# A change to a kernel

A Trainium2 kernel in raw Bass. Each change is traced through the code before it is run; then its result is given, and at the end why.

## The inputs

From the reference program:

~~~python
kernel_name = 'mk_perceiver_d2_seqx_r2_e4c3b0'
~~~

The reference program's inputs, by name, type and shape:

~~~text
x: float32 [1, 512, 512]
ctx_1024: float32 [1, 8192, 512]
mask_BxS2_bk0: bool [1, 8192]
mask_Bx1xSxS2_ik1: int32 [1, 1, 512, 8192]
L0_xattn_Wq: float32 [512, 512]
L0_xattn_bq: float32 [512]
L0_xattn_Wkv: float32 [1024, 512]
L0_xattn_bkv: float32 [1024]
L0_xattn_qn_w: float32 [32]
L0_xattn_qn_b: float32 [32]
L0_xattn_kn_w: float32 [32]
L0_xattn_kn_b: float32 [32]
L0_xattn_Wo: float32 [512, 512]
L0_xattn_bo: float32 [512]
L0_attn_w_qkv: float32 [512, 1536]
L0_attn_b_qkv: float32 [1536]
L0_attn_w_out: float32 [512, 512]
L0_attn_b_out: float32 [512]
L0_ffn_router: float32 [512, 8]
L0_ffn_W1: float32 [8, 512, 2048]
L0_ffn_W2: float32 [8, 2048, 512]
L1_xattn_Wq: float32 [512, 512]
L1_xattn_bq: float32 [512]
L1_xattn_Wk: float32 [512, 512]
L1_xattn_bk: float32 [512]
L1_xattn_Wv: float32 [512, 512]
L1_xattn_bv: float32 [512]
L1_xattn_Wo: float32 [512, 512]
L1_xattn_bo: float32 [512]
L1_attn_cantor_coords: float32 [1024]
L1_attn_Wq: float32 [512, 512]
L1_attn_Wk: float32 [512, 512]
L1_attn_Wv: float32 [512, 512]
L1_attn_Wo: float32 [512, 512]
L1_attn_bo: float32 [512]
L1_ffn_Wg: float32 [512, 8]
L1_ffn_W1: float32 [8, 512, 1024]
L1_ffn_W2: float32 [8, 1024, 512]
~~~

## The kernel

This version passes the check below. Parts that the changes do not touch are left out, as marked.

~~~python
from contextlib import ExitStack
import numpy as np
import concourse.bass as bass
from concourse import mybir
F32 = mybir.dt.float32
F32R = mybir.dt.float32r
BF16 = mybir.dt.bfloat16
I32 = mybir.dt.int32
U8 = mybir.dt.uint8
ALU = mybir.AluOpType
ACT = mybir.ActivationFunctionType
AX = mybir.AxisListType.X
S = 512
# ... lines 14 to 21 left out
class Queue:
    def __init__(self, sem):
        self.sem, self.n, self.items, self.seen = sem, 0, [], {}
    def wait(self, *toks):
        for tok in toks:
            if tok is None:
                continue
            if isinstance(tok, list):
                self.wait(*tok)
                continue
            sem, val = tok
            if self.seen.get(sem.num, 0) < val:
                self.seen[sem.num] = val
                self.items.append(lambda e, sem=sem, val=val: e.wait_ge(sem, val))
    def own(self):
        if self.n:
            self.wait((self.sem, self.n))
    def run(self, f):
        self.items.append(f)
    def sig(self, f):
        self.n += 1
        sem = self.sem
        self.items.append(lambda e: f(e).then_inc(sem, 1))
        return (sem, self.n)
    def dma(self, chan, out, in_):
# ... lines 47 to 49 left out
        self.items.append(lambda e: e.dma_start(out, in_).then_inc(sem, 16))
        return (sem, chan.n)
class PoolQueue(Queue):
    def sig(self, f):
        self.own()
        return Queue.sig(self, f)
def program(nc, A, upto=6):
    ctx = ExitStack()
    with ctx:
# ... lines 59 to 74 left out
        PS = ctx.enter_context(nc.psum_tensor("PS", [128, 8, 512], F32))
        def sem(name):
            return ctx.enter_context(nc.semaphore(name))
        PE, AC, DV, SP = (Queue(sem(n)) for n in ("s_pe", "s_act", "s_dve", "s_sp"))
# ... lines 79 to 91 left out
        def count_of(count_ap, count_tok):
            regs = {}
            for q in queues:
                q.wait(count_tok)
                q.own()
# ... lines 97 to 102 left out
        def repeat(regs, body):
            saved = [(q.sem, q.n, q.seen, q.items) for q in queues]
            banks, rings = list(fb), dict(ring)
# ... lines 106 to 153 left out
        X = at("X", 0, [128, 4, S])
# ... lines 155 to 160 left out
        fb = [[] for _ in range(8)]
        def dv_chain(*ops):
            for f in ops:
                DV.own()
# ... lines 165 to 167 left out
        def rsqrt(v, y, n, eps, mult=1.0, q=None, tmp=None):
# ... lines 169 to 175 left out
            for _ in range(3):
# ... lines 177 to 182 left out
                else:
                    ops.append(lambda e: e.scalar_tensor_tensor(out=y, in0=b, scalar=1.5, in1=y, op0=ALU.add, op1=ALU.mult))
            for f in ops:
                q.own()
                tok = q.sig(f)
            return tok
        BS = small("BS", [128, 4, 6])
        MV = small("MV", [128, 4, 2])
        RS = small("RS", [128, 4])
        def stats(t):
            DV.own()
            return DV.sig(lambda e: e.bn_stats(BS[:, t, :], X[:, t, :]))
        def norm_scale(tx, q):
            DV.wait(tx)
            for t in range(4):
                tb = DV.sig(lambda e, t=t: e.bn_aggr(MV[:, t, :], BS[:, t, :]))
            q.wait(tb)
            return rsqrt(MV[:, :, 1], RS[:, :], 4, 1e-5, 1.0, q, RT)
        def layernorm(XN, tr, free):
            DV.wait(tr, free)
            return [DV.sig(lambda e, t=t: e.tensor_scalar(XN[:, t, :], X[:, t, :], MV[:, t, 0:1], RS[:, t:t + 1],
                                                          ALU.subtract, ALU.mult)) for t in range(4)]
        def transposed(XN, txn, XH, XL, banks, free):
            PE.wait(t_cf)
            out = []
            for k in range(4):
# ... lines 209 to 214 left out
                th = AC.sig(lambda e, k=k: e.activation(XH[:, k, :], PS[:, banks[k], :], ACT.Copy))
# ... lines 216 to 219 left out
                out.append(tl)
            return out
        def split(src, hi, lo, tsrc, free=None, eng=None):
            AC.wait(tsrc, free)
            th = AC.sig(lambda e: e.activation(hi, src, ACT.Copy))
# ... lines 225 to 305 left out
        def centered(raw, hi, lo, banks, tok, later=False):
# ... lines 307 to 333 left out
        def out_weights(w, b, to, free, got):
# ... lines 335 to 341 left out
            def part(k):
                AC.wait(got["w"])
                th = AC.sig(lambda e: e.activation(hi[:, k, :], raw[:, k, :], ACT.Copy))
                DV.wait(th, got["w"])
                got["wo"].append(DV.sig(lambda e: e.tensor_tensor(lo[:, k, :], raw[:, k, :], hi[:, k, :].bitcast(F32), ALU.subtract)))
                if b is not None:
                    DV.wait(got["b"])
                    DV.sig(lambda e: e.tensor_tensor(X[:, k, :], X[:, k, :], BO[:], ALU.add))
            return [load] + [lambda k=k: part(k) for k in range(4)]
        def attend(first, nch, steps, goal, start, scores, turned, stat, flag, side, between=(), before=0, every=1,
# ... lines 352 to 356 left out
            st = {"n": 0, "banks": 2, "free": [list(fb[4]) + start, list(fb[5]) + start]}
            pt_free = [list(start) for _ in PT]
            pa_free = [list(start) for _ in PA]
            exps, pa_tok, mb_free, m_tok, row_tok, e_tok, out = {}, {}, [None], {}, {}, {}, {}
            acc = {"o": list(fb[6]) + start, "l": list(fb[7]) + start}
            def slot():
                if parts[0] == nch * NH and st["banks"] == 2:
                    st["free"] += [list(fb[i]) for i in range(4)]
# ... lines 365 to 369 left out
            def maxima(h):
                g, i = divmod(h, 4)
                mx = MX[:, i, 0:nmx].rearrange("p (t k) -> p t k", t=4)
                DV.own()
# ... lines 374 to 397 left out
            def max_rows(g):
# ... lines 399 to 406 left out
                tok = AC.sig(lambda e: e.activation(MROW[:], PS[0:16, bank, :], ACT.Copy))
# ... lines 408 to 424 left out
            def add_pair(G, i):
# ... lines 426 to 429 left out
                pt_free[r0].append(tok)
                pt_free[r1].append(tok)
            def products(G):
# ... lines 433 to 438 left out
                for i in range(4):
                    r = (4 * G + i) % len(PT)
                    tok = PE.sig(lambda e, i=i, r=r: e.matmul(
                        PS[32 * i:32 * i + 32, 6, q0:q1], stat(4 * g + i, jj), PT[r][:, q0 - s0:q1 - s0],
                        start=jj == 0, stop=jj == NJ - 1, tile_position=(0, 32 * i), skip_group_check=True))
# ... lines 444 to 446 left out
            def totals(G):
# ... lines 448 to 454 left out
                for i in range(4):
# ... lines 456 to 461 left out
                    tok = PE.sig(lambda e, i=i, src=src: e.matmul(
                        PS[32 * i:32 * i + 32, 7, q0:q1], ONE[:, 0:32], src[:, q0 - s0:q1 - s0],
                        start=jj == (1 if pairs else 0), stop=last, tile_position=(0, 32 * i), skip_group_check=True))
                    if pairs:
                        pa_free[a] = [tok]
                    else:
                        pt_free[r].append(tok)
                if last:
                    finish("l", g, tok)
            def finish(which, g, tok):
                bank, dst = (6, OS) if which == "o" else (7, LR)
                if first:
                    AC.wait(tok, start if g == 0 else None)
                    f = 1.0 if flag is None else flag
                    tok = AC.sig(lambda e: e.activation(dst[:, g, :], PS[:, bank, :], ACT.Copy, scale=f))
                else:
# ... lines 478 to 480 left out
                    DV.own()
# ... lines 482 to 484 left out
            def rescale(g):
                DV.wait(e_tok[g], ring.get("eb"))
                s, bank = slot()
                for i in range(4):
                    h, q = 4 * g + i, 32 * i
                    DV.wait(ring.get("eb"))
                    DV.own()
# ... lines 492 to 500 left out
                DV.own()
# ... lines 502 to 505 left out
            def normal(g, c):
                DV.wait(out["o", g], out["l", g], ring.get("rec"))
                DV.own()
                tok = dv_chain(lambda e: e.reciprocal(REC[:, c], LR[:, g, c]),
                               lambda e: e.tensor_tensor(REC[:, c], REC[:, c], OS[:, g, c], ALU.mult))
                def rest():
                    out.setdefault(g, []).append(split(REC[:, c], OTH[g][:, c], OTL[g][:, c], tok))
                return rest
            parts, heads, pend = [0], [0], []
            def do_part():
                h, c = divmod(parts[0], nch)
                scores(h, c)
                parts[0] += 1
                if c == nch - 1:
                    maxima(h)
                    if h % 4 == 3:
                        pend.append([h // 4, 2])
            def due():
                if pend:
                    pend[0][1] -= 1
                    if pend[0][1] <= 0:
                        max_rows(pend.pop(0)[0])
            between = list(between)
            for _ in range(before):
                between.pop(0)()
            k = 0
            while parts[0] < min(goal(-1), nch * NH):
                do_part()
                if between and k % every == 0:
                    between.pop(0)()
                if k % 2:
                    due()
                side(-1000 + k)
                k += 1
            for f in between:
                f()
            while pend:
                due()
            NG = 4 * NJ
            later, lag = [], 3 if pairs else 1
            for G in range(NG + lag + 1):
                want = min(goal(G), nch * NH)
                m = max(0, want - parts[0])
                cut = [(m * i + 3) // 4 for i in range(5)]
                def some(i):
                    for _ in range(cut[i], cut[i + 1]):
                        do_part()
                if G < NG:
                    one(G, 0)
                some(0)
                if G < NG:
                    one(G, 1)
                some(1)
                if 1 <= G <= NG:
                    products(G - 1)
                if G < NG:
                    one(G, 2)
                some(2)
                if G < NG:
                    one(G, 3)
                some(3)
                for f in later:
                    f()
                later = []
                if pairs and G < NG and G % 2:
                    for i in range(4):
                        add_pair(G, i)
                if pairs and G >= 3 and G % 2 == 0 and (G - 3) // 2 < NG // 2:
                    totals(G - 3)
                if not pairs and 1 <= G <= NG:
                    totals(G - 1)
                due()
                for g in range(3):
                    d = G - NJ * (g + 1) - lag
                    w = 64 if pairs else 128
                    if 0 <= d < 512 // w:
                        later.append(normal(g, slice(w * d, w * d + w)))
                side(G)
            for t in range(4):
                later.append(normal(3, slice(128 * t, 128 * t + 128)))
                if t:
                    later.pop(0)()
            later.pop(0)()
            for i, b in enumerate((4, 5, 0, 1, 2, 3)[:st["banks"]]):
                fb[b] = st["free"][i]
            fb[6], fb[7] = acc["o"], acc["l"]
            return out
# ... lines 593 to 615 stand in the diff
               at("WORC", Z + 72 * KB, [128, 4, S]))
        def cross(first, tqs, tkd, tvs, mk, tmk, tr4, start, flag, side, between=(), tiles_after=0, add=None, end=None, before=0, every=1):
            ks_free, ks_tok, kp_free, kp_tok = [None] * 3, {}, [None] * 2, {}
            def gate():
                for q in (DV, AC, PO):
                    q.wait(start)
            def load_stack(h):
                r = h % 3
                SP.wait(ks_free[r], tkd, start if h < 3 else None)
                for n, hl in enumerate((0, 1, 0)):
                    tok = SP.dma(chan(f"ks{r}"), KS[r][32 * n:32 * n + 32, :], KD[hl, 32 * h:32 * h + 32, :])
                ks_tok[h] = tok
            def load_tiles(c):
                r, g, k0 = c % 2, c // 4, 512 * (c % 4)
                SP.wait(kp_free[r], start if c < 2 else None)
                for n, hl in enumerate((0, 1, 0)):
                    SP.dma(chan(f"kp{r}"), KP[r][32 * n:32 * n + 32, :, :],
                           KD[hl, 128 * g:128 * g + 128, k0:k0 + 512].rearrange("(h d) n -> d h n", d=HD))
                kp_tok[c] = SP.dma(chan(f"kp{r}"), KP[r][96:100, :, :], R4[:, k0:k0 + 512].unsqueeze(1).broadcast_to([4, 4, 512]))
            def scores(h, c):
                n = 8 * h + c
                t, half = divmod(c, 2)
                b = 2 * (n % 2)
                PE.wait(tqs, ks_tok[h], fb[b], fb[b + 1])
                for i in range(2):
                    k0 = 1024 * half + 512 * i
                    tok = PE.sig(lambda e, i=i, k0=k0: e.matmul(
                        PS[:, b + i, :], QS[0:96, h, 128 * t:128 * t + 128], KS[h % 3][:, k0:k0 + 512],
                        start=True, stop=True))
                DV.wait(tok, tmk, ring.get(("jk", n % 2)))
                ps = PS[:, b:b + 2, :].rearrange("p a n -> p (a n)")
                ring["jk", n % 2] = dt = DV.sig(lambda e: e.tensor_tensor_reduce(
                    JK[n % 2][:], ps, mk(t, half), 1.0, -3e38, ALU.add, ALU.max, MX[:, h % 4, c:c + 1]))
                fb[b] = fb[b + 1] = [dt]
                if c == 7:
                    ks_free[h % 3] = tok
                    if end is not None:
                        end[:] = [tok, dt]
                    if h + 3 < NH:
                        load_stack(h + 3)
            def turned(h, j, bank):
                c = 4 * (h // 4) + j // 4
                r, k0 = c % 2, 128 * (j % 4)
                PE.wait(kp_tok[c])
                if add is None:
                    tok = PE.sig(lambda e: e.matmul(PS[:, bank, :], KP[r][:, h % 4, k0:k0 + 128], QS[0:100, h, :],
                                                    start=True, stop=True))
                else:
                    tok = PE.sig(lambda e: add(
                        e, e.matmul(PS[:, bank, :], KP[r][:, h % 4, k0:k0 + 128], QS[0:100, h, :],
                                    start=True, stop=not add.more), j, PS[:, bank, :]))
                if h % 4 == 3 and j % 4 == 3:
                    kp_free[r] = tok
                    if c + 2 < 16:
                        load_tiles(c + 2)
                return tok
            load_stack(0)
            if callable(tmk):
                tmk = tmk()
            load_stack(1)
            load_stack(2)
            loaded, between = [], list(between)
            if len(between) > tiles_after:
                between.insert(tiles_after, lambda: room.__setitem__(0, True))
            if before:
                between.insert(before, gate)
                before += 1
            else:
                gate()
            room = [False]
            def side2(G):
                if not loaded and (room[0] or not between or G >= 0):
                    loaded.append(0)
                    SP.wait((PE.sem, PE.n), tr4() if callable(tr4) else tr4)
                    load_tiles(0)
                    load_tiles(1)
                side(G)
            def goal(G):
                if G < 0:
                    return 38
                return 38 + 2 * (G + 1)
            return attend(first, 8, range(16), goal, start, scores, turned,
                          lambda h, j: V[:, j, h, :], flag, side2, between, before, every)
# ... lines 699 to 740 left out
        t_x = SP.dma(chan("x"), X[:], A["x"].rearrange("(t p) d -> p t d", p=128))
# ... lines 742 to 758 left out
        def head_norm(rows, lh, ll, wh, wl, tw, bias, tb, ws, bs, write, between=None):
# ... lines 760 to 763 left out
            for i in range(2):
# ... lines 765 to 776 left out
                DV.own()
                ring["sq", i] = tr = DV.sig(lambda e, i=i: e.tensor_reduce(
                    SU[:, 16 * i:16 * i + 16], SQ[:, i, :].rearrange("p (h d) -> p h d", d=HD), AX, ALU.add))
                if between:
                    between(i)
# ... lines 782 to 791 left out
            def turn():
# ... lines 793 to 805 left out
                th = AC.sig(lambda e: e.activation(KHL[:, r, 0], FUL[:], ACT.Copy))
# ... lines 807 to 811 left out
                tails.append(tail)
            scales.append(scale)
            turns.append(turn)
# ... lines 815 to 839 left out
        def context(hb, tct, C, src=CT, lo=None):
            r, q = hb % 2, C[hb]
            AC.wait(tct, ring.get(("ch", q)))
            th = AC.sig(lambda e: e.activation(CH[q][:], src[:, r], ACT.Copy))
# ... lines 844 to 847 left out
        def value_parts(hb, i, tch, twv, tbv, tvs, C, bank=None):
# ... lines 849 to 851 left out
            def part(m):
# ... lines 853 to 865 left out
                tvs.append(tv)
# ... lines 867 to 870 left out
        def key_write(hb, tkd, KHL=KHL):
            def f(r, th, tl):
# ... lines 873 to 877 left out
                tkd.append(tok)
            return f
        def project0(twk, tbk, twv, tbv, blocks, tct, tch, C, now, hooks):
            tkd, tvs, left = [], [], []
            todo = [(hb, i) for hb in range(8) for i in range(2)]
            for hb in range(8):
# ... lines 884 to 887 left out
                def between(i, hb=hb):
# ... lines 889 to 894 left out
                head_norm(tch[hb], lambda k, i: ch[:, k, 128 * i:128 * i + 128],
                          lambda k, i: cl[:, k, 128 * i:128 * i + 128],
                          lambda k: WKH[:, k, :], lambda k: WKL[:, k, :], twk, BC[:, 0, :], tbk,
                          HN[:, 2:3], HN[:, 3:4], key_write(hb, tkd), between)
# ... lines 899 to 960 left out
        for t in range(4):
            tok = stats(t)
# ... lines 963 to 989 left out
        def cross0(first, tqs, tkd, tvs, left, tr4):
# ... lines 991 to 996 left out
            todo = list(range(64)) if upto >= 4 else []
# ... lines 998 to 1062 left out
        between = []
        if upto >= 4:
# ... lines 1065 to 1067 left out
            between = [active[1], ordering[0], lambda: l1.update(ord=ordering[1]())]
        t_x = out_project(got["wo"], heads, WOC, between)
# ... lines 1070 to 1117 left out
        def project_stack(c, g, bank, dst, txt, tw, bias, tb, free):
# ... lines 1119 to 1126 left out
            DV.own()
# ... lines 1128 to 1139 left out
        def self_attend(w, bqk, bv, wo, bo, local, tx, ends):
# ... lines 1141 to 1145 left out
            txn = layernorm(XN1, norm_scale(tx, DV), ends)
# ... lines 1147 to 1169 left out
            tk = list(stack(KT, KSS, (0, 1, 0), "kst", tk, free))
            for g in range(4):
                tq = project_stack("q", g, 4 + g % 4, QTS, txt, tw["q"], bq, tb, None)
            tq = list(stack(QTS, QS, (0, 0, 1), "qst", tq, tw["q"]))
            tv = []
            for j in range(4):
# ... lines 1176 to 1187 left out
                tv.append(tok)
# ... lines 1189 to 1264 left out
        def choose(regs, x, ways):
# ... lines 1266 to 1281 left out
            own = [chan(f"x{i}") for i in range(3)]
            was = [(q.items, q.sem, q.n, q.seen) for q in qs]
            inner = []
            for _, body in ways:
                for q, c, (_, _, _, seen) in zip(qs, own, was):
                    q.items, q.sem, q.n, q.seen = [], c.sem, c.n, dict(seen)
                body()
                inner.append([(q.items, q.n) for q in qs])
            toks = []
            for i, (q, c, (items, sm, n, seen)) in enumerate(zip(qs, own, was)):
# ... lines 1292 to 1296 left out
                toks.append((c.sem, c.n))
            return toks
        def experts(layer, tx, ends, hooks, redo=None):
# ... lines 1300 to 1316 left out
            def prep1(s, q2=DV):
                r, q = s % 3, s % 2
                AC.wait(fw[1, s], w1_free[q])
                th = AC.sig(lambda e: e.activation(W1H[q][:], W1R[r][:], ACT.Copy))
                q2.wait(th, fw[1, s], w1_free[q])
                w1t[s] = q2.sig(lambda e: e.tensor_tensor(W1L[q][:], W1R[r][:], W1H[q][:].bitcast(F32), ALU.subtract))
            def prep2(s, a=2, d=1):
                r, q = s % 3, s % 2
                AC.wait(fw[2, s], w2_free[q])
                ta = AC.sig(lambda e: e.activation(W2H[q][:, 0:a, :], W2R[r][:, 0:a, :], ACT.Copy))
# ... lines 1327 to 1344 left out
            txn = layernorm(XNF, norm_scale(tx, DV), ends)
# ... lines 1346 to 1350 left out
            for k, b in enumerate(banks):
# ... lines 1352 to 1360 left out
                else:
                    fb[b] = [q.sig(lambda e, k=k, b=b: e.activation(XTF[:, k, :], PS[:, b, :], ACT.Copy))]
            PE.wait(fb[0], fb[1])
            for k in range(4):
                PE.wait(fb[banks[k]])
                tok = PE.sig(lambda e, k=k: e.matmul(PS[32 * k:32 * k + 32, 0, :], RWT[:, k, :], XTF[:, k, :], start=True,
                                                     stop=True, tile_position=(0, 32 * k), skip_group_check=True))
            AC.wait(tok)
            tok = AC.sig(lambda e: e.activation(HF[0][:], PS[:, 0, :], ACT.Copy))
# ... lines 1370 to 1414 left out
            def select(x):
                r = x % 2
                DV.wait(sel_free[r])
                DV.own()
                for t in range(4):
                    sel_t[r] = DV.sig(lambda e, t=t: e.tensor_scalar(SEL[r][:, t, :], slots, PM[:, t, x:x + 1], None, ALU.is_equal))
            def table(x):
# ... lines 1422 to 1429 left out
                DV.own()
# ... lines 1431 to 1459 left out
            def places(*which):
                ops = []
                for i in which:
# ... lines 1463 to 1474 left out
                    ops.append(lambda e, i=i: e.tensor_copy(SLI[:, :, i], SLF[:, :, i]))
                return dv_chain(*ops)
            def turn(base, tcn, hooks):
# ... lines 1478 to 1490 left out
                def tokens(x):
                    for c in range(2):
# ... lines 1493 to 1501 left out
                        th = AC.sig(lambda e, n=n, ps=ps: e.activation(XGH[n][:], ps, ACT.Copy))
# ... lines 1503 to 1524 left out
                def turned(c, s):
# ... lines 1526 to 1532 left out
                    th = AC.sig(lambda e: e.activation(HTH[c][:], ps, ACT.Copy))
# ... lines 1534 to 1554 left out
                def few_first(s):
                    x = s // nfb
                    PE.wait(fw[1, s], xgt[x, 1], fb[1])
                    for k in range(4):
                        tok = PE.sig(lambda e, k=k: e.matmul(
                            PS[32 * k:32 * k + 32, 1, :], XGF[x % 2][:, k, :], W1R[s % 3][:, k, :], start=True, stop=True,
                            tile_position=(0, 32 * k), skip_group_check=True))
                    AC.wait(tok, hf_free[1])
                    hf_t[1] = AC.sig(lambda e: e.activation(HF[1][:], PS[:, 1, :], ACT.Copy))
# ... lines 1564 to 1574 left out
                def few_second(s):
# ... lines 1576 to 1585 left out
                    for i, w in enumerate(ws):
                        for k in range(4):
                            tok = PE.sig(lambda e, i=i, k=k, w=w: e.matmul(
                                PS[32 * k:32 * k + 32, 5, :], HX[:, k, :], w[:, k, :].bitcast(F32), start=f == 0 and i == 0,
                                stop=f == nfb - 1 and i == len(ws) - 1, tile_position=(0, 32 * k), skip_group_check=True))
                    if f == nfb - 1:
                        AC.wait(tok, ys_free[1])
                        AC.sig(lambda e: e.activation(YS[1][:], PS[:, 5, :], ACT.Copy))
                def few_sum():
# ... lines 1595 to 1597 left out
                    AC.sig(lambda e: e.activation(YS[1][0:32, :], PS[0:32, 5, :], ACT.Copy))
# ... lines 1599 to 1619 left out
                for s in range(NS_ + 3):
# ... lines 1621 to 1638 left out
                    if s >= 3 and (s - 3) % nfb == nfb - 1:
                        jobs.append(((s - 3) // nfb, lambda: None, few_sum))
                    for d, many, few in ((2, lambda s: second(1, s), few_second), (1, lambda s: turned(1, s), few_turned),
                                         (0, lambda s: first(1, s), few_first)):
                        if 0 <= s - d < NS_:
                            jobs.append(((s - d) // nfb, lambda f=many, s=s - d: f(s), lambda f=few, s=s - d: f(s)))
# ... lines 1645 to 1685 left out
            def combine(tsl, tys, first=True):
# ... lines 1687 to 1697 left out
                def part(n):
                    t, i = divmod(n, 2)
                    DV.wait(toks[n])
                    DV.own()
                    yg_free[n % 4] = tok = DV.sig(lambda e, n=n, t=t, i=i: e.scalar_tensor_tensor(
                        out=X[:, t, :], in0=YG[n % 4][:], scalar=GT[:, t, i:i + 1], in1=X[:, t, :], op0=ALU.mult, op1=ALU.add))
                    if n + 4 < 8:
                        fetch(n + 4)
                    return stats(t) if i and layer == 0 and first else tok
# ... lines 1707 to 1765 left out
        def shared(tmk):
# ... lines 1767 to 1788 left out
            tr = AC.sig(lambda e: e.activation(UR[:], MK[0:1, 0, :], ACT.Copy, scale=uf))
# ... lines 1790 to 1832 left out
        def attend1(first, tqs, tkd, tvs, tmk, tr4, start, side, between, end):
# ... lines 1834 to 1843 left out
            heads = cross(first, tqs, tkd, tvs, lambda t, half: MK[:, t, 1024 * half:1024 * half + 1024], tmk, tr4,
                          start, None, side, between, 6, add, end)
# ... lines 1846 to 1891 left out
        def cross1(combines):
# ... lines 1893 to 1914 left out
            def q_project():
                for g in range(4):
# ... lines 1917 to 1923 left out
                    DV.own()
# ... lines 1925 to 1928 left out
                st["qs"] = list(stack(QT, QS, (0, 0, 1), "qs", [th, tl], tok))
# ... lines 1930 to 2001 left out
        t_out = SP.dma(chan("out"), A["out"].rearrange("(t p) d -> p t d", p=128), X[:])
# ... lines 2003 to 2043 left out
    before = np.triu(np.ones((128, 128), np.float32), 1)
# ... lines 2045 to 2080 left out
~~~

## The check

Each version is built for the chip and then run in the instruction-level simulator with its race detector on. The run must end, and the outputs must be finite and agree with the reference within bounds. A version can fail by a data race, a semaphore race, a deadlock, NaN or inf, wrong values, a read of memory that it has not written, or a refusal by the build. The simulator fills memory that was never written with NaN and refuses most reads of bytes that still belong to an earlier tile.

## Change 1, to the kernel above

~~~diff
--- before.py
+++ after.py
@@ -593,23 +593,27 @@
         def out_project(tw, heads, WO, between=()):
             hi, lo, _ = WO
             PE.wait(tw)
-            between = list(between)
+            between, added = list(between), []
             for g in range(4):
                 if g and between:
                     between.pop(0)()
                 for t in range(4):
                     PE.wait(heads[g][t] if g == 3 else heads[g][-1])
-                    if g == 0:
-                        PE.wait(fb[t])
+                    PE.wait(added[t] if g else fb[t])
                     for n, (a, b) in enumerate(((OTH, hi), (OTH, lo), (OTL, hi))):
                         tok = PE.sig(lambda e, g=g, t=t, a=a, b=b, n=n: e.matmul(
                             PS[:, t, :], a[g][:, 128 * t:128 * t + 128], b[:, g, :],
-                            start=g == 0 and n == 0, stop=g == 3 and n == 2))
+                            start=g == 0 and n == 0, stop=g in (0, 3) and n == 2, skip_group_check=g > 0))
+                    if g == 0:
+                        DV.wait(tok)
+                        DV.own()
+                        added.append(DV.sig(lambda e, t=t: e.tensor_tensor(PS[:, t, :], PS[:, t, :], X[:, t, :], ALU.add)))
                     if g == 3:
                         DV.wait(tok)
-                        fb[t] = [DV.sig(lambda e, t=t: e.tensor_tensor(X[:, t, :], X[:, t, :], PS[:, t, :], ALU.add))]
-                        tx = stats(t)
-            return tx
+                        tok = DV.sig(lambda e, t=t: e.bn_stats(BS[:, t, :], PS[:, t, :]))
+                        AC.wait(tok)
+                        fb[t] = [tok, AC.sig(lambda e, t=t: e.activation(X[:, t, :], PS[:, t, :], ACT.Copy))]
+            return [fb[t] for t in range(4)]
         KS = [at(f"KS{i}", Z + o * KB, [96, 2048], F32R) for i, o in enumerate((0, 8, 72))]
         KP = [at(f"KP{i}", Z + (56 + 8 * i) * KB, [100, 4, 512], F32R) for i in range(2)]
         WOC = (at("WOHC", Z, [128, 4, S], F32R), at("WOLC", Z + 8 * KB, [128, 4, S], F32R),
~~~

### Trace

1. The diff, in order:
- Hunk line 1 adds the list `added` beside `between`.
- Hunk line 2 makes PE wait on `added[t]` for g = 1..3, and on `fb[t]` only for g = 0.
- The matmul flags change: `stop` is also true at g = 0, n = 2, and `skip_group_check` is set for g > 0. Banks 0..3 are touched.
- A new DVE `tensor_tensor` after g = 0 adds `X[:, t, :]` into `PS[:, t, :]` in place and signals on the DVE semaphore.
- At g = 3 `bn_stats` reads PSUM and writes `BS[:, t, :]`. ScalarE then copies PSUM into `X`. `fb[t]` becomes two tokens.
- The return becomes a list of four lists instead of one DVE token.

2. Operand legality. The add has one PSUM input and one SBUF input, fp32, with 128 partitions by 512 columns, which is one 2 KiB bank. The Trainium skill's PSUM page allows VectorE one PSUM tensor input and 4-byte writes to PSUM. `bn_stats` takes one PSUM input of 512 elements, the same length that `stats` gave it from `X`. The ACT copy reads fp32 PSUM and writes fp32 SBUF. All three engines and memories are legal.

3. Does accumulation survive a DVE write? For t = 0, g = 0 the matmuls are n = 0 `start=True`, n = 1 `start=False`, n = 2 `start=False, stop=True`. The first clears bank 0's bits and sets them on every column of all four quadrants: the stationary `a[g][:, 128 * t:128 * t + 128]` has 128 columns and `b[:, g, :]` has 512. The PSUM page states that VectorE writes neither set nor clear these bits, and that a later matmul without the start flag adds onto engine data where the bit is set. The bit is set everywhere here. At g = 1, 2, 3 all nine matmuls have `start=False`, so they add to product + X. The page's warning concerns a seed where a clear bit lets it be overwritten; here the seed comes after the clearing matmul, in the same bank, and nothing printed clears bank t between.

4. Could the group checker object? The group is closed at g = 0, n = 2 before the DVE reads it, and the later matmuls carry `skip_group_check=True`. The reads meet closed groups.

5. Bank order for g = 0. For t = 0 PE waits `fb[0]`, issues three matmuls, and `tok` is the third's token; PE completes matmuls in order. `DV.wait(tok)` precedes the add. PE goes on to bank 1 while DVE works in bank 0, so the banks differ. `added` then has four entries after t = 3. At g = 1, t = 0 PE waits `added[0]`; g = 2, t = 2 asks for `added[2]`, already seen, so no new wait is emitted and none is needed. At g = 3, t = 3 the index is `added[3]`. The list is full before any g > 0 trip. No PE write overlaps the DVE add.

6. Is X complete when it is now read, earlier than before? The old read was at g = 3, after three `between` calls; the new one is before all of them. The printed writer is the bias in `part(k)`: `X[:, k, :] + BO[:]` on DVE, emitted after each `got["wo"].append`. `PE.wait(tw)` on `got["wo"]` walks the list at call time, so the weight parts were emitted before `out_project`, and their bias adds are earlier on the DVE queue. `DV.own()` before the new add waits for DVE's last signal. In the printed caller, `between` holds `active[1]`, `ordering[0]` and an `ordering[1]` update, not weight parts. Their bodies are left out, as are the other callers. No printed line writes X in that window.

7. Bank order at g = 3. `DV.wait(tok)` orders `bn_stats` after the last matmul of bank t; `AC.wait(tok)`, with `tok` rebound to the `bn_stats` signal, orders the ACT read after the DVE read of the same bank. Reads against reads also collide by the PSUM page, so this wait matters, and it is present. PE is on bank t + 1 meanwhile.

8. ACT now writes X. Its earlier readers on DVE are ordered through add, `added[t]`, PE, `tok`, `bn_stats`, ACT. The last old access, the add, precedes through that chain, and `DV.own()` covers those before it.

9. The removed `stats(t)` took a `DV.own()` with it. Could `bn_stats` overwrite BS while an old `bn_aggr` reads it? That `bn_aggr` lies in an earlier norm, and `DV.own()` at g = 0 has waited for all DVE work before it. Four `bn_stats` write separate `BS[:, t, :]` slices. The missing self-wait leaves nothing unordered in the printed lines.

10. Who consumes the return? `Queue.wait` tests `isinstance(tok, list)` and recurses, so `[[dv, ac], ...]` flattens; the tuples inside unpack as `sem, val`. `norm_scale(tx, q)` does `DV.wait(tx)`, which takes in four `bn_stats` tokens and four ACT tokens. `bn_aggr` therefore sees BS, and `layernorm`, later on the same DVE queue, reads X after the ACT writes. `combine`'s X update and the next bias add sit on DVE too; in `experts` and `self_attend` the printed norm takes `tx` first. Later uses of `t_x` are left out.

11. Does `fb[t]` as a two-token list suit its users? `PE.wait(fb[b])` and `list(fb[i])` both accept it. A later matmul into bank t waits for the ACT copy, so the bank is not overwritten early. Printed code rebinds `fb[b]`, so the returned lists stay as made.

12. Could the queues cycle? The DVE add waits PE g = 0, which waits `heads[0][-1]` and `fb[t]`, emitted earlier in `attend`. PE g = 1 waits the add, already queued. ACT copies wait DVE and nothing earlier waits on them. Every wait points backwards in emission order.

13. Values: X + sum in another fp32 order, with the residual counted once; the ACT Copy replaces X rather than adding. `bn_stats` sees the same final sum that X receives.

14. The riskiest access is the matmul at g = 1 accumulating onto DVE-written PSUM; `PE.wait(added[t] if g else fb[t])` orders it, and the bits set by g = 0 make it add. The next riskiest, ACT's write to X, is closed by the ACT tokens in the returned list. Remaining doubt lies in omitted callers. The forecast is that the version passes.

Verdict before the run: it passes the check (chance of passing: 85 in 100).

### Result

The version passed the check.

## Why change 1 passed

A near version failed with a data race:

~~~text
PsumBankConflict: PSUM bank conflict (core 0): DVE READ(PS) and the earlier Activation READ(PS) both use PSUM bank 0, partitions 0-31, and nothing orders them: the earlier instruction is Activation instruction #420 and engine DVE is only synchronized with Activation instructions through #419.
Prior Instruction I-29410 : ACT Activation wait:S[s_pe]>=1297 out=[dt.float32@X_49_set:[[2048, 128], [1, 512]]] in=[dt.float32@PS_set:[[4096, 128], [1, 512]], 0, 1, 0] func=ActivationFunctionType.Copy  update:S[s_act]++1
Current Instruction I-38550 : DVE BNStats wait:S[s_pe]>=1297 out=[dt.float32@BS_56_set:[[24, 128], [1, 6]]] in=[dt.float32@PS_set:[[4096, 128], [1, 512]]]  update:S[s_dve]++1
~~~

From that version to this one:

~~~diff
--- before.py
+++ after.py
@@ -610,8 +610,8 @@
                         added.append(DV.sig(lambda e, t=t: e.tensor_tensor(PS[:, t, :], PS[:, t, :], X[:, t, :], ALU.add)))
                     if g == 3:
+                        DV.wait(tok)
+                        tok = DV.sig(lambda e, t=t: e.bn_stats(BS[:, t, :], PS[:, t, :]))
                         AC.wait(tok)
-                        DV.wait(tok)
-                        fb[t] = [AC.sig(lambda e, t=t: e.activation(X[:, t, :], PS[:, t, :], ACT.Copy)),
-                                 DV.sig(lambda e, t=t: e.bn_stats(BS[:, t, :], PS[:, t, :]))]
+                        fb[t] = [tok, AC.sig(lambda e, t=t: e.activation(X[:, t, :], PS[:, t, :], ACT.Copy))]
             return [fb[t] for t in range(4)]
         KS = [at(f"KS{i}", Z + o * KB, [96, 2048], F32R) for i, o in enumerate((0, 8, 72))]
~~~

The tightest spot is the last group, where each of banks 0 to 3 of PS now gets two readers on different engines: `bn_stats` on DVE and the ACT copy into `X`. Both need the last matmul only, so a wait on PE alone leaves them free to run together. The skill's PSUM page counts two engines on one bank and quadrant as a collision, reads against reads included.

The near version had exactly that. Its `AC.wait(tok)` and `DV.wait(tok)` both named the PE token, and the message shows both instructions with `wait:S[s_pe]>=1297`, on bank 0, partitions 0-31, with DVE synchronized only through Activation instruction #419 while the copy is #420. In the passing version `tok = DV.sig(lambda e, t=t: e.bn_stats(...))` rebinds `tok`, so the following `AC.wait(tok)` waits for the DVE read.

The other new risk is matmuls adding onto a bank that DVE wrote. By the same page VectorE writes leave the written bits alone; the g = 0 matmuls set them across the bank, so later matmuls without `start` add. `PE.wait(added[t] if g else fb[t])` orders them. The returned lists carry the ACT tokens to `DV.wait(tx)` in `norm_scale`.

On a chip. No chip run of this version is shown, and a pass in the simulator leaves that open.

The trace in hindsight. The forecast was right. Step 7 decided it: it saw that the rebound `tok` orders the ACT read after the DVE read, and that reads collide too.

Step 6 rested on left-out bodies of `active` and `ordering` and on unseen callers, and step 10 left the uses of `t_x` open. The pass settles, for the simulated run, that X is complete at the earlier read, that the list return suits its callers, that the simulator's group checker does not object to the g > 0 matmuls, and that the removed `DV.own()` in `stats` was not needed there.

To carry over. When a change lets a second engine read a PSUM bank after the last matmul, check that the two readers are ordered with each other and not only with the matmul, because two reads of one bank and quadrant also collide.
